# A change to a kernel

A Trainium2 kernel in Tile for eight cores. Each change is traced through the code before it is run; then its result is given, and at the end why.

## The inputs

From the reference program:

~~~python
kernel_name = 'mk_conv_preact_d2_conv_nchw384_80dfd4'
~~~

The reference program's inputs, by name, type and shape, before any split over the cores:

~~~text
x: bfloat16 [1, 384, 192, 192]
L0_conv_w_qkv: bfloat16 [1152, 384]
L0_conv_b_qkv: bfloat16 [1152]
L0_conv_w_dw: bfloat16 [1152, 1, 3, 3]
L0_conv_b_dw: bfloat16 [1152]
L0_conv_w_proj: bfloat16 [384, 384]
L0_conv_b_proj: bfloat16 [384]
L0_conv_temperature: bfloat16 [8, 1, 1]
L0_conv_a1: bfloat16 [1]
L0_conv_a2: bfloat16 [1]
L0_conv_a3: bfloat16 [1]
L0_conv_a4: bfloat16 [1]
L1_conv_w_large: bfloat16 [384, 1, 13, 13]
L1_conv_w_small: bfloat16 [384, 1, 3, 3]
L1_conv_g_l: bfloat16 [384]
L1_conv_b_l: bfloat16 [384]
L1_conv_m_l: bfloat16 [384]
L1_conv_v_l: bfloat16 [384]
L1_conv_g_s: bfloat16 [384]
L1_conv_b_s: bfloat16 [384]
L1_conv_m_s: bfloat16 [384]
L1_conv_v_s: bfloat16 [384]
L1_conv_g_i: bfloat16 [384]
L1_conv_b_i: bfloat16 [384]
L1_conv_m_i: bfloat16 [384]
L1_conv_v_i: bfloat16 [384]
~~~

## The kernel

This version passes the check below. Parts that the changes do not touch are left out, as marked.

~~~python
import numpy as np
import ml_dtypes
from contextlib import ExitStack
from concourse import bass, mybir
from concourse.libnrt import ArmIdentity
from concourse.kernels.custom_comms.operand import get_peer_info
BF = mybir.dt.bfloat16
F32 = mybir.dt.float32
ALU = mybir.AluOpType
ACTF = mybir.ActivationFunctionType
AX = mybir.AxisListType
ET = mybir.EngineType
PSUM = bass.MemoryType.PSUM
SH = ("core_a", "core_b", "hbm")
GROUPS = [list(range(8))]
def input_shard_spec():
    spec = {
        "L1_conv_w_large": (SH, None, None, None),
        "L1_conv_w_small": (SH, None, None, None),
    }
    for k in "lsi":
        for p in "gbmv":
            spec[f"L1_conv_{p}_{k}"] = (SH,)
    return spec
def _consts():
    c = {}
    eye = np.eye(128, dtype=np.float32)
    c["bfc"] = np.concatenate([eye, eye[::-1], np.tile(np.eye(32, dtype=np.float32), (4, 1))], 1).astype(ml_dtypes.bfloat16)
# ... lines 29 to 31 left out
    hm = np.zeros((128, 3, 4), np.float32)
    for i in range(3):
        for p in range(128):
            hm[p, i, (128 * i + p) // 48 - 2 * i] = 1.0
    p = np.arange(128)
    top, bot, rgt = p % 4 < 2, p % 4 >= 2, p >= 88
    msk = np.stack([top, bot, rgt, top | rgt, bot | rgt], 1).astype(np.float32)
    sel = np.zeros((128, 4, 128), np.float32)
    for p in range(128):
        for i in range(4):
            sel[p, i, 32 * i + p % 32] = 1.0
    c["fc"] = np.concatenate([eye, gi.reshape(3, 128, 32).transpose(1, 0, 2).reshape(128, 96), hm.reshape(128, 12),
                              msk, sel.reshape(128, 512)], 1).copy()
    c["gindT"] = ((gi > 0).astype(np.float32).T).reshape(32, 384).copy()
    hi = np.zeros((8, 384), np.float32)
    hi[ch // 48, ch] = 1.0
    c["hind"] = hi
    rm = np.ones((8, 128, 2), np.float32)
    rm[0, :, 0] = 0.0
    rm[7, :, 1] = 0.0
    c["rowmask"] = rm
    gs = np.zeros((8, 32, 4), np.float32)
    for r in range(8):
        for g in range(4):
# ... lines 56 to 58 left out
def kernel(tc, ins, outs):
# ... lines 60 to 62 left out
    pid = nc.partition_id()
    C = {k: nc.inline_tensor(v, name="kc_" + k) for k, v in _consts().items()}
    pa_of = {}
    for k in range(128):
        a = ArmIdentity(k, n=128)
        pa_of[a.logical] = a.pa
    gb = [nc.dram_tensor(f"gb{n}", [8, 96, 1536], BF) for n in range(12)]
    w2d = nc.dram_tensor("w2d", [48, 13824], BF)
    pscr = nc.dram_tensor("pscr", [48, 2], F32)
    dq = [nc.sync, nc.scalar]
    def rsqrt(out, in_, eps):
        nc.vector.tensor_scalar(out=out, in0=in_, scalar1=eps, scalar2=None, op0=ALU.add)
        nc.scalar.activation(out=out, in_=out, func=ACTF.Sqrt)
        nc.vector.reciprocal(out=out, in_=out)
    es = ExitStack()
    with es:
        cp = es.enter_context(tc.tile_pool(name="const", bufs=1))
        xpp = es.enter_context(tc.tile_pool(name="xpp", bufs=1))
        pxs = es.enter_context(tc.tile_pool(name="pxs", bufs=1))
        p1_cm = tc.tile_pool(name="p1", bufs=1)
        p1 = p1_cm.__enter__()
        ps1_cm = tc.tile_pool(name="ps1", bufs=1, space=PSUM)
        ps1 = ps1_cm.__enter__()
        dctr = [0]
        def psd():
            t = ps1.tile([128, 512], F32, name=f"d{dctr[0] % 4}")
            dctr[0] += 1
            return t
        def psb():
            return ps1.tile([128, 512], F32, name="pb")
        xs = [pxs.tile([128, 28, 192], BF, name=f"xs{i}") for i in range(3)]
        for hh in range(2):
            for i in (2, 0, 1):
                dq[(i + hh) % 2].dma_start(
                    out=xs[i][:, 2 + 12 * hh:14 + 12 * hh, :],
                    in_=x[0, 128 * i:128 * i + 128, bass.ds(pid * 24 + 12 * hh, 12), :])
        bfc = cp.tile([128, 288], BF, name="bfc")
        nc.sync.dma_start(out=bfc[:], in_=C["bfc"][:, :])
        ident, flip, eye32 = bfc[:, 0:128], bfc[:, 128:256], bfc[:, 256:288]
        wn = xpp.tile([128, 9, 384], BF, name="xp0")
        nc.sync.dma_start(out=wn[:], in_=ins["L0_conv_w_qkv"][:, :].rearrange("(t p) c -> p t c", p=128))
        fc = cp.tile([128, 753], F32, name="fc")
        nc.sync.dma_start(out=fc[:], in_=C["fc"][:, :])
        identf = fc[:, 0:128]
        gind = fc[:, 128:224].rearrange("p (i g) -> p i g", i=3)
        hm = fc[:, 224:236].rearrange("p (i q) -> p i q", i=3)
        msk = fc[:, 236:241]
        sel = fc[:, 241:753].rearrange("p (i q) -> p i q", i=4)
        wdw = cp.tile([128, 9, 9], BF, name="wdw")
        nc.sync.dma_start(out=wdw[:], in_=ins["L0_conv_w_dw"][:, :, :, :].rearrange("(t p) o a b -> p t (o a b)", p=128))
        for dst, row in ((0, ((pid + 7) % 8) * 24 + 22), (26, ((pid + 1) % 8) * 24)):
            for i in range(3):
                nc.sync.dma_start(out=xs[i][:, dst:dst + 2, :], in_=x[0, 128 * i:128 * i + 128, bass.ds(row, 2), :])
        gindT = cp.tile([32, 3, 128], F32, name="gindT")
        nc.sync.dma_start(out=gindT[:].rearrange("p a b -> p (a b)"), in_=C["gindT"][:, :])
        bq9 = cp.tile([9, 128], BF, name="bq9")
        nc.sync.dma_start(out=bq9[:], in_=ins["L0_conv_b_qkv"][:].rearrange("(t p) -> t p", p=128))
        bd36 = cp.tile([36, 4, 32], BF, name="bd36")
        bd36r = cp.tile([36, 32], BF, name="bd36r")
        nc.sync.dma_start(out=bd36r[:], in_=ins["L0_conv_b_dw"][:].rearrange("(t c) -> t c", c=32))
        nc.gpsimd.tensor_copy(out=bd36[:], in_=bd36r[:].unsqueeze(1).to_broadcast([36, 4, 32]))
        rmask = cp.tile([128, 2], F32, name="rmask")
        nc.sync.dma_start(out=rmask[:], in_=C["rowmask"][bass.ds(pid, 1), :, :].rearrange("o p t -> (o p) t"))
        gsel = cp.tile([32, 4], F32, name="gsel")
        nc.sync.dma_start(out=gsel[:], in_=C["gsel"][bass.ds(pid, 1), :, :].rearrange("o p t -> (o p) t"))
        onesf = cp.tile([128, 128], F32, name="onesf")
        nc.gpsimd.memset(onesf[:], 1.0)
        onesn = cp.tile([128, 128], F32, name="onesn")
        nc.gpsimd.memset(onesn[:], 1.0 / (12 * 36864))
        epsc = cp.tile([128, 1], F32, name="epsc")
        nc.gpsimd.memset(epsc[:], 1e-5)
        eighth = cp.tile([8, 1], F32, name="eighth")
        nc.gpsimd.memset(eighth[:], 0.125)
        st = cp.tile([128, 3, 2], F32, name="st")
        junk = xpp.tile([128, 4608], BF, name="xp2")
        s2 = cp.tile([128, 2, 2], F32, name="s2")
# ... lines 139 to 143 left out
        for i in range(2):
            bns.append(cp.tile([128, 10, 6], F32, name=f"bn{i}"))
# ... lines 146 to 156 left out
        pt = psb()
# ... lines 158 to 160 left out
        sg = cp.tile([1, 64], F32, name="sg")
        nc.vector.tensor_copy(out=sg[:], in_=pt[0:1, 0:64])
        sr = cp.tile([8, 64], F32, name="sr")
        with tc.collective(replica_groups=GROUPS, shared_outs=[sr[:]], sems=1) as cc:
            (rs,) = cc.sems
            inc = cc.remote_dma_broadcast_einops(sr[:], sg[:], remote_sem=rs, repeat="R p c -> S (R p) c")
            cc.wait_inc(rs, inc, acquire=[sr[:]])
        WT = [p1.tile([128, 1152], BF, name=f"WT{i}") for i in range(3)]
        for i in range(3):
# ... lines 170 to 174 left out
        dgb = p1.tile([128, 9, 9, 32], BF, name="dgb")
# ... lines 176 to 178 left out
        bcol = cp.tile([128, 9], F32, name="bcol")
        bd4 = cp.tile([128, 36], F32, name="bd4")
        pt = psb()
# ... lines 182 to 185 left out
        pt = psb()
        for k in range(2):
            nc.tensor.matmul(pt[0:32, k:k + 1], lhsT=sr[:, 32 * k:32 * k + 32], rhs=eighth[:], start=True, stop=True)
        mr = cp.tile([32, 2], F32, name="mr")
        mr2 = cp.tile([32, 2], F32, name="mr2")
# ... lines 191 to 194 left out
        mrc = cp.tile([128, 3, 2], F32, name="mrc")
        pt = psb()
        for i in range(3):
            nc.tensor.matmul(pt[:, 2 * i:2 * i + 2], lhsT=gindT[:, i, :], rhs=mr2[:], start=True, stop=True)
        nc.vector.tensor_copy(out=mrc[:].rearrange("p a b -> p (a b)"), in_=pt[:, 0:6])
        nmb = cp.tile([128, 3], BF, name="nmb")
        nc.vector.tensor_copy(out=nmb[:], in_=mrc[:, :, 0])
        for i in range(3):
            nc.vector.tensor_scalar(out=WT[i][:], in0=WT[i][:], scalar1=mrc[:, i, 1:2], scalar2=None, op0=ALU.mult)
        bq = cp.tile([128, 3, 9], F32, name="bq")
        ml = cp.tile([32, 128], F32, name="ml")
        mx = cp.tile([128, 4], F32, name="mx")
        def own_means():
            nc.vector.tensor_scalar(out=ml[:], in0=onesf[0:32, :], scalar1=mr[:, 0:1], scalar2=None, op0=ALU.mult)
            pt = psb()
            nc.tensor.matmul(pt[:, 0:4], lhsT=ml[:], rhs=gsel[:], start=True, stop=True)
            nc.vector.tensor_copy(out=mx[:], in_=pt[:, 0:4])
        def qkv_bias():
            pt = psb()
            for o in range(9):
                for i in range(3):
                    nc.tensor.matmul(pt[:, o:o + 1], lhsT=WT[i][:, 128 * o:128 * o + 128], rhs=nmb[:, i:i + 1], start=(i == 0), stop=(i == 2))
            nc.vector.tensor_tensor(out=bq[:, 0, :], in0=pt[:, 0:9], in1=bcol[:], op=ALU.add)
            nc.vector.tensor_scalar(out=bq[:, 1, :], in0=bq[:, 0, :], scalar1=rmask[:, 0:1], scalar2=None, op0=ALU.mult)
            nc.vector.tensor_scalar(out=bq[:, 2, :], in0=bq[:, 0, :], scalar1=rmask[:, 1:2], scalar2=None, op0=ALU.mult)
        pq = {}
        qkT = p1.tile([96, 12, 768], BF, name="qkT")
        v = {}
        nsq = p1.tile([128, 6, 4], F32, name="nsq")
        def qkv(o, hooks={}):
            pq[o] = p1.tile([128, 14, 98], BF, name="pq", bufs=4)
            nc.gpsimd.memset(pq[o][:, :, 0:1], 0.0)
            nc.gpsimd.memset(pq[o][:, :, 97:98], 0.0)
            tmp = p1.tile([128, 14, 96], F32, name="pooled", bufs=2)
            for it in range(14):
                pm = ps1.tile([128, 512], F32, name="pm", bufs=3)
                for i in range(3):
                    nc.tensor.matmul(pm[:, 0:384], lhsT=WT[i][:, 128 * o:128 * o + 128],
                                     rhs=xs[i][:, 2 * it:2 * it + 2, :], start=(i == 0), stop=(i == 2))
                nc.vector.tensor_reduce(out=tmp[:, it, :], in_=pm[:, 0:384].rearrange("p (r w t) -> p w r t", r=2, t=2),
                                        axis=AX.XY, op=ALU.max)
                if o == 0 and it == 2:
                    qkv_bias()
                if it in hooks:
                    hooks[it]()
            nc.scalar.activation(out=pq[o][:, 1:13, 1:97], in_=tmp[:, 1:13, :], func=ACTF.Identity, bias=bq[:, 0, o:o + 1])
            nc.scalar.activation(out=pq[o][:, 0, 1:97], in_=tmp[:, 0, :], func=ACTF.Identity, bias=bq[:, 1, o:o + 1], scale=rmask[:, 0:1])
            nc.scalar.activation(out=pq[o][:, 13, 1:97], in_=tmp[:, 13, :], func=ACTF.Identity, bias=bq[:, 2, o:o + 1], scale=rmask[:, 1:2])
        def dw(o, tag="qc", bufs=2):
            ps = [psd() for _ in range(4)]
            for t in range(9):
                dy, dx = divmod(t, 3)
                for j in range(4):
                    for i in range(4):
                        nc.tensor.matmul(ps[i][32 * j:32 * j + 32, 0:288], lhsT=dgb[32 * i:32 * i + 32, o, t, :],
                                         rhs=pq[o][32 * i:32 * i + 32, 3 * j + dy:3 * j + dy + 3, dx:dx + 96],
                                         start=(t == 0), stop=(t == 8))
            d = p1.tile([128, 4, 288], BF, name=tag, bufs=bufs)
            for i in range(4):
                nc.scalar.activation(out=d[:, i, :], in_=ps[i][:, 0:288], func=ACTF.Identity, bias=bd4[:, 4 * o + i:4 * o + i + 1])
            return d
        def dw_qk(o):
            d = dw(o)
            sj = p1.tile([128, 288], BF, name="sj", bufs=2)
            for i in range(4):
                nc.scalar.activation(out=sj[:], in_=d[:, i, :], func=ACTF.Square, accum_out=nsq[:, o, i:i + 1])
            return d
        def tr_qk(o, d):
            for r in range(3):
                pb = psb()
                for i in range(4):
                    nc.tensor.matmul(pb[0:96, 128 * i:128 * i + 128], lhsT=d[:, i, 96 * r:96 * r + 96], rhs=ident, start=True, stop=True)
                nc.vector.tensor_copy(out=qkT[:, 4 * r:4 * r + 4, 128 * o:128 * o + 128].rearrange("p j (i c) -> p j i c", i=4),
                                      in_=pb[0:96, :].rearrange("p (i j c) -> p j i c", i=4, j=4))
        def dw_v(k):
            v[k] = dw(6 + k, "vd", 3)
        ds = {}
        xp = {}
        def load_x(pool, g):
            t = pool.tile([96, 26, 192], BF, name=f"xp{g}")
            nc.gpsimd.memset(t[0:12, 0:2, :], 0.0)
            xc = x[0, bass.ds(pid * 48 + 12 * g, 12), :, :]
            nc.sync.dma_start(out=t[:, 2:26, :], in_=xc.rearrange("c (s h) w -> s c (h w)", s=8))
            nc.sync.dma_start(out=t[12:96, 0:2, :], in_=xc.rearrange("c (s h) w -> s c h w", s=8)[0:7, :, 22:24, :].rearrange("s c h w -> s c (h w)"))
            xp[g] = t
        for o in range(6):
            qkv(o)
            if o >= 1:
                ds[o - 1] = dw_qk(o - 1)
            if o >= 2:
                tr_qk(o - 2, ds.pop(o - 2))
            if o == 0:
                wpn = xpp.tile([128, 3, 384], BF, name="xp1")
                nc.sync.dma_start(out=wpn[:], in_=ins["L0_conv_w_proj"][:, :].rearrange("(t p) c -> p t c", p=128))
                bpr = cp.tile([96, 4], BF, name="bpr")
# ... lines 290 to 293 left out
                tmpr = cp.tile([8, 1], BF, name="tmpr")
                nc.sync.dma_start(out=tmpr[:], in_=ins["L0_conv_temperature"][:, :, :].rearrange("h a b -> h (a b)"))
                hind = cp.tile([8, 3, 128], F32, name="hind")
                nc.sync.dma_start(out=hind[:].rearrange("p a b -> p (a b)"), in_=C["hind"][:, :])
                acol = cp.tile([128, 4], BF, name="acol")
                for k in range(4):
                    nc.sync.dma_start(out=acol[:, k:k + 1], in_=ins[f"L0_conv_a{k + 1}"][:].partition_broadcast(128))
                P = [cp.tile([96, 13, 96], BF, name=f"P{g}") for g in range(4)]
                for g in range(4):
                    nc.gpsimd.memset(P[g][0:12, 0, :], 0.0)
                wl = cp.tile([48, 169], BF, name="wl")
                nc.sync.dma_start(out=wl[:], in_=ins["L1_conv_w_large"][:, :, :, :].rearrange("c o a b -> c (o a b)"))
                ws = cp.tile([48, 9], BF, name="ws")
                nc.sync.dma_start(out=ws[:], in_=ins["L1_conv_w_small"][:, :, :, :].rearrange("c o a b -> c (o a b)"))
                bnp = cp.tile([48, 3, 4], BF, name="bnp")
# ... lines 309 to 311 left out
            if o == 1:
                load_x(xpp, 0)
                load_x(xpp, 2)
                bs = cp.tile([48, 3], F32, name="bs")
                rsqrt(bs[:], bnp[:, :, 3], 1e-5)
                nc.vector.tensor_tensor(out=bs[:], in0=bs[:], in1=bnp[:, :, 0], op=ALU.mult)
                bsh = cp.tile([48, 3], F32, name="bsh")
                nc.vector.tensor_tensor(out=bsh[:], in0=bs[:], in1=bnp[:, :, 2], op=ALU.mult)
                nc.vector.tensor_tensor(out=bsh[:], in0=bnp[:, :, 1], in1=bsh[:], op=ALU.subtract)
                scol = cp.tile([48, 2], F32, name="scol")
                nc.vector.tensor_reduce(out=scol[:, 0:1], in_=bsh[:], axis=AX.X, op=ALU.add)
                wf = p1.tile([48, 13, 13], F32, name="wf")
# ... lines 324 to 327 left out
                wz = p1.tile([48, 29, 32], BF, name="wz")
# ... lines 329 to 331 left out
                for cq in range(4):
                    w2 = xpp.tile([48, 8, 27, 16], BF, name="xp1")
# ... lines 334 to 337 left out
                srow = cp.tile([128, 48, 2], F32, name="srow")
                nc.sync.dma_start(out=srow[:], in_=pscr[:, :].partition_broadcast(128))
                wts = []
                for gq in range(4):
                    w = cp.tile([128, 12, 384], BF, name=f"wt{gq}")
# ... lines 343 to 346 left out
                WpT = [p1.tile([128, 384], BF, name=f"WpT{i}") for i in range(3)]
                for i in range(3):
                    pt = psb()
                    for t in range(3):
                        nc.tensor.matmul(pt[:, 128 * t:128 * t + 128], lhsT=wpn[:, t, 128 * i:128 * i + 128], rhs=ident, start=True, stop=True)
                    nc.scalar.copy(out=WpT[i][:].rearrange("p (g S c) -> p g S c", S=8, g=4), in_=pt[:, 0:384].rearrange("p (S g c) -> p g S c", S=8, g=4))
                load_x(xpp, 1)
            if o == 2:
                own_means()
        def f5():
            ds[5] = dw_qk(5)
        QS = [[0, 1, 2], [0, 1, 2, 3], [1, 2, 3]]
        def compress(dst, i, src):
            for n, q in enumerate(QS[i]):
                if n == 0:
                    nc.vector.tensor_scalar(out=dst, in0=src[:, 48 * q:48 * q + 48], scalar1=hm[:, i, q:q + 1], scalar2=None, op0=ALU.mult)
                else:
                    nc.vector.scalar_tensor_tensor(out=dst, in0=src[:, 48 * q:48 * q + 48], scalar=hm[:, i, q:q + 1], in1=dst, op0=ALU.mult, op1=ALU.add)
        pay = p1.tile([128, 150], F32, name="pay")
        rS = p1.tile([128, 8, 150], F32, name="rS")
        def gram():
            pb = psb()
            for i in range(4):
                nc.tensor.matmul(pb[:, 0:6], lhsT=sel[:, i, :], rhs=nsq[:, :, i], start=(i == 0), stop=(i == 3))
            nc.scalar.copy(out=pay[:, 144:150], in_=pb[:, 0:6])
            for i in range(3):
                pb = psd()
                for t in range(12):
                    nc.tensor.matmul(pb[:, 0:192], lhsT=qkT[:, t, 128 * i:128 * i + 128],
                                     rhs=qkT[:, t, 384 + 96 * i:384 + 96 * i + 192], start=(t == 0), stop=(t == 11))
                compress(pay[:, 48 * i:48 * i + 48], i, pb)
            with tc.collective(replica_groups=GROUPS, shared_outs=[rS[:]], sems=1) as cc:
                (rs,) = cc.sems
                inc = cc.remote_dma_broadcast_einops(rS[:], pay[:], remote_sem=rs, repeat="R p f -> S p R f")
                cc.wait_inc(rs, inc, acquire=[rS[:]])
        Af = p1.tile([128, 3, 384], BF, name="Af")
        nc.gpsimd.memset(Af[:], 0.0)
        GS = [range(0, 5), range(3, 9), range(7, 12)]
        prs = [(t, g) for t in range(3) for g in GS[t]]
        A4 = p1.tile([128, 16, 128], BF, name="A4")
        def attn():
            tot = p1.tile([128, 150], F32, name="tot")
            nc.vector.tensor_reduce(out=tot[:], in_=rS[:].rearrange("p r f -> p f r"), axis=AX.X, op=ALU.add)
            rn = p1.tile([128, 6], F32, name="rn")
            nc.scalar.activation(out=rn[:], in_=tot[:, 144:150], func=ACTF.Sqrt)
            nc.vector.tensor_scalar(out=rn[:], in0=rn[:], scalar1=1e-12, scalar2=None, op0=ALU.max)
            nc.vector.reciprocal(out=rn[:], in_=rn[:])
            tmpf = p1.tile([8, 1], F32, name="tmpf")
            nc.vector.tensor_copy(out=tmpf[:], in_=tmpr[:])
            yield
            pb = psb()
            for i in range(3):
                nc.tensor.matmul(pb[:, i:i + 1], lhsT=hind[:, i, :], rhs=tmpf[:], start=True, stop=True)
            rqt = p1.tile([128, 3], F32, name="rqt")
            nc.vector.tensor_tensor(out=rqt[:], in0=pb[:, 0:3], in1=rn[:, 0:3], op=ALU.mult)
            yield
            kr = psb()
            for i in range(3):
                dk = p1.tile([128, 128], F32, name=f"dk{i}")
                nc.vector.tensor_scalar(out=dk[:], in0=identf, scalar1=rn[:, 3 + i:4 + i], scalar2=None, op0=ALU.mult)
                nc.tensor.matmul(kr[:, 128 * i:128 * i + 128], lhsT=onesf[:], rhs=dk[:], start=True, stop=True)
            acf = p1.tile([128, 4], F32, name="acf")
            nc.vector.tensor_copy(out=acf[:], in_=acol[:])
            yield
            krc = p1.tile([128, 3, 48], F32, name="krc")
            at = p1.tile([128, 3, 48], F32, name="at")
            for i in range(3):
                compress(krc[:, i, :], i, kr[:, 96 * i:96 * i + 192])
                if i < 2:
                    yield
                nc.vector.scalar_tensor_tensor(out=at[:, i, :], in0=tot[:, 48 * i:48 * i + 48], scalar=rqt[:, i:i + 1],
                                               in1=krc[:, i, :], op0=ALU.mult, op1=ALU.mult)
            m8 = p1.tile([128, 3, 40], F32, name="m8")
            wk = [p1.tile([128, 48], F32, name=f"wk{i}") for i in range(3)]
            ng = p1.tile([128, 3], F32, name="ng")
            e = p1.tile([128, 3, 48], F32, name="e")
            for r in range(5):
                yield
                for i in range(3):
                    cur = at[:, i, :] if r == 0 else wk[i][:]
                    nc.vector.max(out=m8[:, i, 8 * r:8 * r + 8], in_=cur)
                    if r < 4:
                        nc.vector.match_replace(out=wk[i][:], in_to_replace=m8[:, i, 8 * r:8 * r + 8], in_values=cur, imm_value=-1e30)
                if r == 0:
                    nc.vector.tensor_scalar(out=ng[:], in0=m8[:, :, 0], scalar1=-1.0, scalar2=None, op0=ALU.mult)
                    for i in range(3):
                        nc.scalar.activation(out=e[:, i, :], in_=at[:, i, :], func=ACTF.Exp, bias=ng[:, i:i + 1])
            wg = p1.tile([1, 1], F32, name="wg")
            nc.scalar.activation(out=wg[:], in_=e[0:1, 2, 0:1], func=ACTF.Gelu)
            su = p1.tile([128, 3, 4], F32, name="su")
            em = [[p1.tile([128, 48], F32, name=f"em{i}{k}") for k in range(4)] for i in range(3)]
            for i in range(3):
                yield
                for k, kk in enumerate((24, 32, 36, 38)):
                    nc.vector.scalar_tensor_tensor(out=em[i][k][:], in0=at[:, i, :], scalar=m8[:, i, kk - 1:kk], in1=e[:, i, :],
                                                   op0=ALU.is_ge, op1=ALU.mult, accum_out=su[:, i, k:k + 1])
            nc.vector.reciprocal(out=su[:], in_=su[:])
            nc.vector.tensor_tensor(out=su[:], in0=su[:], in1=acf[:].unsqueeze(1).to_broadcast([128, 3, 4]), op=ALU.mult)
            for i in range(3):
                yield
                nc.vector.tensor_scalar(out=em[i][0][:], in0=em[i][0][:], scalar1=su[:, i, 0:1], scalar2=None, op0=ALU.mult)
                for k in range(1, 4):
                    nc.vector.scalar_tensor_tensor(out=em[i][0][:], in0=em[i][k][:], scalar=su[:, i, k:k + 1], in1=em[i][0][:], op0=ALU.mult, op1=ALU.add)
                yield
                for n, q in enumerate(QS[i]):
                    dst = Af[:, i, 48 * (2 * i + q):48 * (2 * i + q) + 48]
                    if n % 2:
                        nc.scalar.activation(out=dst, in_=em[i][0][:], func=ACTF.Copy, scale=hm[:, i, q:q + 1])
                    else:
                        nc.vector.tensor_scalar(out=dst, in0=em[i][0][:], scalar1=hm[:, i, q:q + 1], scalar2=None, op0=ALU.mult)
        def attn_t():
            for b4 in range(4):
                pb = psd()
                for n in range(4):
                    t, g = prs[4 * b4 + n]
                    for j in range(4):
                        nc.tensor.matmul(pb[32 * j:32 * j + 32, 128 * n:128 * n + 128], lhsT=Af[:, t, 32 * g:32 * g + 32], rhs=ident, start=True, stop=True)
                dst = A4[:, 4 * b4:4 * b4 + 4, :].rearrange("p a b -> p (a b)")
                if b4 % 2:
                    nc.scalar.copy(out=dst, in_=pb[:])
                else:
                    nc.vector.tensor_copy(out=dst, in_=pb[:])
        def chain(*fs):
            for f in fs:
                f()
        gen = attn()
        def step(n=1):
            for _ in range(n):
                next(gen, None)
        def hooks(first, extra):
            h = {it: step for it in range(first, 14)}
            for it, f in extra.items():
                h[it] = (lambda f, old: lambda: chain(f, old))(f, h.get(it, lambda: None))
            return h
        qkv(6, {2: f5, 4: lambda: tr_qk(4, ds.pop(4)), 7: lambda: tr_qk(5, ds.pop(5)), 9: gram})
        qkv(7, hooks(1, {4: lambda: dw_v(0)}))
        qkv(8, hooks(0, {4: lambda: dw_v(1)}))
        step(99)
        attn_t()
        dw_v(2)
        bpf = p1.tile([96, 4], F32, name="bpf")
        nc.vector.tensor_copy(out=bpf[:], in_=bpr[:])
        gl = [p1.tile([128, 1152], BF, name="pq", bufs=4) for i in range(3)]
        pja = p1.tile([96, 4, 1152], BF, name="qkT")
        pj = [pja[:, g, :] for g in range(4)]
        for t in range(3):
            pss = [psd() for _ in range(4)] if t % 2 == 0 else [ps1.tile([128, 512], F32, name="pm", bufs=3) for _ in range(3)] + [psb()]
            gs = list(GS[t])
            for g in gs:
                for j in range(4):
                    nc.tensor.matmul(pss[j][:, 0:288], lhsT=A4[32 * j:32 * j + 32, prs.index((t, g)), :],
                                     rhs=v[g // 4][32 * j:32 * j + 32, g % 4, :], start=(g == gs[0]), stop=(g == gs[-1]))
            for j in range(4):
                nc.scalar.activation(out=gl[t][:, 288 * j:288 * j + 288], in_=pss[j][:, 0:288], func=ACTF.Gelu)
        with tc.collective(replica_groups=GROUPS, shared_outs=[t[:] for t in P], sems=4) as cc:
            inc = {}
            for g in range(4):
                for a in range(3):
                    pb = psd()
                    for i in range(3):
                        nc.tensor.matmul(pb[0:96, 0:384], lhsT=WpT[i][:, 96 * g:96 * g + 96],
# ... lines 508 to 513 left out
            for g in range(4):
                cc.wait_inc(cc.sems[g], inc[g], acquire=[P[g][:]])
        warm = cp.tile([1, 2], F32, name="warm")
        nc.scalar.activation(out=warm[:, 0:1], in_=pj[3][0:1, 1151:1152], func=ACTF.Sqrt, scale=0.0)
        ps1_cm.__exit__(None, None, None)
        p1_cm.__exit__(None, None, None)
        p2 = es.enter_context(tc.tile_pool(name="p2", bufs=1, reuse_waits="tile"))
        ps2 = es.enter_context(tc.tile_pool(name="ps2", bufs=1, space=PSUM, reuse_waits="tile"))
        def ps():
            return ps2.tile([128, 512], F32, name="ps", bufs=8)
# ... lines 524 to 526 left out
        ev = [0]
        def evac(dst, src):
            ev[0] += 1
            if ev[0] % 3 == 0:
                nc.vector.tensor_copy(out=dst, in_=src)
            else:
                nc.scalar.copy(out=dst, in_=src)
        def add(g):
            t = pxs.tile([96, 7, 208, 4], BF, name=f"xs{g % 3}")
# ... lines 536 to 548 left out
        def squares(g):
            cl = p2.tile([96, 5], F32, name=f"cols{g}")
            cols[g] = cl
            sqd = p2.tile([96, 2304], BF, name="sqj")
            xx = x2[g]
            pv = P[g][:, 1:13, :].rearrange("p a b -> p (a b)")
            nc.scalar.activation(out=pv, in_=pv, func=ACTF.Identity, accum_out=cl[:, 0:1])
            def sq(ap, n, k):
                o = sqd[:, 0:n * ap.shape[2]].rearrange("p (a b) -> p a b", a=n)
                nc.scalar.activation(out=o, in_=ap, func=ACTF.Square, accum_out=cl[:, k:k + 1])
# ... lines 559 to 562 left out
        def stats(g):
            pb = ps()
            nc.tensor.matmul(pb[:, 0:5], lhsT=onesn[0:96, :], rhs=cols[g][:], start=True, stop=True)
            t = p2.tile([128, 8], F32, name=f"st{g}")
# ... lines 567 to 570 left out
            mp = p2.tile([128, 5], F32, name=f"mp{g}")
# ... lines 572 to 574 left out
            br = p2.tile([128, 12], F32, name=f"br{g}")
            nc.vector.scalar_tensor_tensor(out=br[:], in0=srow[:, 12 * g:12 * g + 12, 1], scalar=t[:, 6:7], in1=srow[:, 12 * g:12 * g + 12, 0], op0=ALU.mult, op1=ALU.add)
            st[g] = (t, br, mp)
        STEPS = [(0, 0), (0, 1), (0, 2), (1, 0), (1, 2), (2, 0), (2, 2), (3, 0), (3, 2), (4, 0), (4, 2), (5, 0), (5, 2), (6, 0),
                 (1, 1), (2, 1), (3, 1), (4, 1), (5, 1)]
        def transposes(g, s0, s1):
            if s0 == 0:
                xT[g] = p2.tile([128, 12, 51, 12], BF, name="xT", bufs=2)
# ... lines 583 to 595 left out
        def pads(g):
# ... lines 597 to 599 left out
            nc.gpsimd.tensor_copy(out=xt[:, :, 0:51:50, :], in_=mean.unsqueeze(2).unsqueeze(3).to_broadcast([128, 12, 2, 12]))
            def plus(eng, ap, m):
                eng.tensor_scalar(out=ap, in0=ap, scalar1=m, scalar2=None, op0=ALU.add)
            plus(nc.vector, xt[:, :, 1, 0:11], mp[:, 0:1])
# ... lines 604 to 608 left out
        def conv(g):
            t, br, _ = st[g]
            yt = p2.tile([128, 12, 3, 8, 12], BF, name="y", bufs=2)
            for c in range(12):
                pb = ps()
                for kk in range(5):
                    nc.tensor.matmul(pb[:, 0:288], lhsT=wts[g][:, c, 64 * kk:64 * kk + 128],
                                     rhs=xT[g][:, c, kk:kk + 47:2, :], start=(kk == 0), stop=(kk == 4))
                yo = yt[:, :, :, :, c].rearrange("p j a s -> p s a j")
                yi = pb[:, 0:288].rearrange("p (s a j) -> p s a j", s=8, a=3)
                nc.scalar.activation(out=yo, in_=yi, func=ACTF.Identity, scale=t[:, 3:4], bias=br[:, c:c + 1])
            y[g] = yt
        def back(g, a):
            o = p2.tile([96, 8, 192], BF, name="o", bufs=3)
# ... lines 623 to 633 left out
        def oview(r, g, a):
            return out[0, 48 * r + 12 * g:48 * r + 12 * g + 12, :, :].rearrange("c (s a h) w -> a s c (h w)", s=8, a=3)[a]
        def send(g):
            def slots(pool, nm):
                t = pool.tile([128, 3, 1536], BF, name=nm)
                return [t[0:96, k, :] for k in range(3)]
# ... lines 640 to 648 left out
            def dest(a, r):
                return sl[ns * a + r - 1] if r <= ns else gb[3 * g + a][r, :, :]
            shared = list(sl) + ([gb[3 * g + a][:, :, :] for a in range(3)] if ns < 7 else [])
            with tc.collective(replica_groups=GROUPS, shared_outs=shared, sems=3, alternate_barrier_sems=True) as cc:
                def receive(arm, a):
                    acq = [dest(a, r) for r in range(1, ns + 1)] + ([gb[3 * g + a][:, :, :]] if ns < 7 else [])
                    tot_inc = sum(bin(get_peer_info(pa_of[arm.logical + r], arm.pa).peer_dma_mask).count("1") for r in range(1, 8))
                    cc.wait_inc(cc.sems[a], tot_inc, acquire=acq)
                    for r in range(1, 8):
                        nc.sync.dma_start(out=oview(r, g, a), in_=dest(a, r) if r <= ns else gb[3 * g + a][r, :, :].rearrange("(s c) e -> s c e", s=8))
                for a in range(3):
                    of = back(g, a)[:].rearrange("p h w -> p (h w)")
                    for arm in tc.SwitchCoreId([ET.Pool, ET.SP], n=128):
                        rank = arm.logical % 8
                        if rank == 0:
                            nc.sync.dma_start(out=oview(0, g, a), in_=of)
                            if a == 0:
                                cc.wait_entry_barrier(synchronizes=shared)
                            else:
                                receive(arm, a - 1)
# ... lines 669 to 694 left out
~~~

## The check

Each version is built for the chip and then run in the instruction-level simulator with its race detector on. The run must end, and the outputs must be finite and agree with the reference within bounds. A version can fail by a data race, a semaphore race, a deadlock, NaN or inf, wrong values, a read of memory that it has not written, or a refusal by the build. The simulator fills memory that was never written with NaN and refuses most reads of bytes that still belong to an earlier tile. Tile gives a tile its slot at its first write; tiles of one tag take their slots in the order in which the code first writes them, while other ready work may be reordered; a deadlock over slots is found when the kernel is built. The race detector takes semaphore waits and drains, with what follows from them, as order. Queue order serves between TensorE's matmuls and transposes, except in the row-tile case below; on another engine it does not order a compute instruction's write after an earlier compute instruction's read, whatever the distance. It also counts as data races, when nothing orders them, two engines on one PSUM bank and 32-partition quadrant, reads included; two matmuls from different row tiles of one tiling mode into one bank and quadrant; and two Pool instructions in which different Q7 cores both read or both write the same 16 partitions, the cores being counted from each operand's start partition. A wait on an engine's compute instruction covers its earlier compute instructions. Most reads of SBUF or PSUM bytes last written under another tensor's name are refused, padding included.

## Change 1, to the kernel above

~~~diff
--- before.py
+++ after.py
@@ -40,8 +40,12 @@
     for p in range(128):
         for i in range(4):
             sel[p, i, 32 * i + p % 32] = 1.0
+    s48 = np.zeros((128, 3, 48), np.float32)
+    for i in range(3):
+        for q in range(128):
+            s48[q, i, (128 * i + q) % 48] = 1.0
     c["fc"] = np.concatenate([eye, gi.reshape(3, 128, 32).transpose(1, 0, 2).reshape(128, 96), hm.reshape(128, 12),
-                              msk, sel.reshape(128, 512)], 1).copy()
+                              msk, s48.reshape(128, 144), sel.reshape(128, 512)], 1).copy()
     c["gindT"] = ((gi > 0).astype(np.float32).T).reshape(32, 384).copy()
     hi = np.zeros((8, 384), np.float32)
     hi[ch // 48, ch] = 1.0
@@ -101,13 +105,14 @@
         ident, flip, eye32 = bfc[:, 0:128], bfc[:, 128:256], bfc[:, 256:288]
         wn = xpp.tile([128, 9, 384], BF, name="xp0")
         nc.sync.dma_start(out=wn[:], in_=ins["L0_conv_w_qkv"][:, :].rearrange("(t p) c -> p t c", p=128))
-        fc = cp.tile([128, 753], F32, name="fc")
+        fc = cp.tile([128, 897], F32, name="fc")
         nc.sync.dma_start(out=fc[:], in_=C["fc"][:, :])
         identf = fc[:, 0:128]
         gind = fc[:, 128:224].rearrange("p (i g) -> p i g", i=3)
         hm = fc[:, 224:236].rearrange("p (i q) -> p i q", i=3)
         msk = fc[:, 236:241]
-        sel = fc[:, 241:753].rearrange("p (i q) -> p i q", i=4)
+        sel48 = fc[:, 241:385].rearrange("p (i q) -> p i q", i=3)
+        sel = fc[:, 385:897].rearrange("p (i q) -> p i q", i=4)
         wdw = cp.tile([128, 9, 9], BF, name="wdw")
         nc.sync.dma_start(out=wdw[:], in_=ins["L0_conv_w_dw"][:, :, :, :].rearrange("(t p) o a b -> p t (o a b)", p=128))
         for dst, row in ((0, ((pid + 7) % 8) * 24 + 22), (26, ((pid + 1) % 8) * 24)):
@@ -221,12 +226,12 @@
         qkT = p1.tile([96, 12, 768], BF, name="qkT")
         v = {}
         nsq = p1.tile([128, 6, 4], F32, name="nsq")
-        def qkv(o, hooks={}):
+        def qkv(o, hooks={}, halo=False):
             pq[o] = p1.tile([128, 14, 98], BF, name="pq", bufs=4)
             nc.gpsimd.memset(pq[o][:, :, 0:1], 0.0)
             nc.gpsimd.memset(pq[o][:, :, 97:98], 0.0)
             tmp = p1.tile([128, 14, 96], F32, name="pooled", bufs=2)
-            for it in range(14):
+            for it in (range(14) if halo else range(1, 13)):
                 pm = ps1.tile([128, 512], F32, name="pm", bufs=3)
                 for i in range(3):
                     nc.tensor.matmul(pm[:, 0:384], lhsT=WT[i][:, 128 * o:128 * o + 128],
@@ -238,8 +243,24 @@
                 if it in hooks:
                     hooks[it]()
             nc.scalar.activation(out=pq[o][:, 1:13, 1:97], in_=tmp[:, 1:13, :], func=ACTF.Identity, bias=bq[:, 0, o:o + 1])
+            if not halo:
+                exch(o)
+                return
             nc.scalar.activation(out=pq[o][:, 0, 1:97], in_=tmp[:, 0, :], func=ACTF.Identity, bias=bq[:, 1, o:o + 1], scale=rmask[:, 0:1])
             nc.scalar.activation(out=pq[o][:, 13, 1:97], in_=tmp[:, 13, :], func=ACTF.Identity, bias=bq[:, 2, o:o + 1], scale=rmask[:, 1:2])
+        def exch(o):
+            for arm in tc.SwitchCoreId([ET.Pool], n=128):
+                rank = arm.logical % 8
+                tot_inc = 0
+                for q, row, slot in ((rank - 1, 1, 1), (rank + 1, 12, 0)):
+                    if 0 <= q < 8:
+                        peer = pa_of[arm.logical - rank + q]
+                        info = get_peer_info(arm.pa, peer)
+                        pcc.remote_dma(hal[:, o, slot, :], pq[o][:, row, 1:97], remote_sem=pcc.sems[o],
+                                       pid=info.peer_pid, routing_id=info.peer_routing_id, dma_engine_mask=info.peer_dma_mask)
+                        tot_inc += bin(get_peer_info(peer, arm.pa).peer_dma_mask).count("1")
+                pcc.wait_inc(pcc.sems[o], tot_inc, acquire=[hal[:, o, :, :]])
+            nc.gpsimd.tensor_copy(out=pq[o][:, 0:14:13, 1:97], in_=hal[:, o, :, :])
         def dw(o, tag="qc", bufs=2):
             ps = [psd() for _ in range(4)]
             for t in range(9):
@@ -264,12 +285,17 @@
                 pb = psb()
                 for i in range(4):
                     nc.tensor.matmul(pb[0:96, 128 * i:128 * i + 128], lhsT=d[:, i, 96 * r:96 * r + 96], rhs=ident, start=True, stop=True)
-                nc.vector.tensor_copy(out=qkT[:, 4 * r:4 * r + 4, 128 * o:128 * o + 128].rearrange("p j (i c) -> p j i c", i=4),
+                nc.scalar.copy(out=qkT[:, 4 * r:4 * r + 4, 128 * o:128 * o + 128].rearrange("p j (i c) -> p j i c", i=4),
                                       in_=pb[0:96, :].rearrange("p (i j c) -> p j i c", i=4, j=4))
         def dw_v(k):
             v[k] = dw(6 + k, "vd", 3)
         ds = {}
         xp = {}
+        hal = cp.tile([128, 8, 2, 96], BF, name="hal")
+        nc.gpsimd.memset(hal[:], 0.0)
+        rS = p1.tile([128, 8, 150], F32, name="rS")
+        pcc_cm = tc.collective(replica_groups=GROUPS, shared_outs=[hal[:], rS[:]], sems=9)
+        pcc = pcc_cm.__enter__()
         def load_x(pool, g):
             t = pool.tile([96, 26, 192], BF, name=f"xp{g}")
             nc.gpsimd.memset(t[0:12, 0:2, :], 0.0)
@@ -353,6 +379,22 @@
                 load_x(xpp, 1)
             if o == 2:
                 own_means()
+                HP = [(k, i) for i in range(3) for k in range(3) if abs(k - i) < 2]
+                HM = p1.tile([128, 7, 128], F32, name="HM")
+                for h0, h1 in ((0, 4), (4, 7)):
+                    pt = psd()
+                    for n, (k, i) in enumerate(HP[h0:h1]):
+                        nc.tensor.matmul(pt[:, 128 * n:128 * n + 128], lhsT=hind[:, k, :], rhs=hind[:, i, :], start=True, stop=True)
+                    nc.scalar.copy(out=HM[:, h0:h1, :].rearrange("p a b -> p (a b)"), in_=pt[:, 0:128 * (h1 - h0)])
+                tmpf = p1.tile([8, 1], F32, name="tmpf")
+                nc.gpsimd.tensor_copy(out=tmpf[:], in_=tmpr[:])
+                pt = psb()
+                for i in range(3):
+                    nc.tensor.matmul(pt[:, i:i + 1], lhsT=hind[:, i, :], rhs=tmpf[:], start=True, stop=True)
+                tq = p1.tile([128, 3], F32, name="tq")
+                nc.scalar.copy(out=tq[:], in_=pt[:, 0:3])
+                acf = p1.tile([128, 4], F32, name="acf")
+                nc.gpsimd.tensor_copy(out=acf[:], in_=acol[:])
         def f5():
             ds[5] = dw_qk(5)
         QS = [[0, 1, 2], [0, 1, 2, 3], [1, 2, 3]]
@@ -363,7 +405,6 @@
                 else:
                     nc.vector.scalar_tensor_tensor(out=dst, in0=src[:, 48 * q:48 * q + 48], scalar=hm[:, i, q:q + 1], in1=dst, op0=ALU.mult, op1=ALU.add)
         pay = p1.tile([128, 150], F32, name="pay")
-        rS = p1.tile([128, 8, 150], F32, name="rS")
         def gram():
             pb = psb()
             for i in range(4):
@@ -375,85 +416,85 @@
                     nc.tensor.matmul(pb[:, 0:192], lhsT=qkT[:, t, 128 * i:128 * i + 128],
                                      rhs=qkT[:, t, 384 + 96 * i:384 + 96 * i + 192], start=(t == 0), stop=(t == 11))
                 compress(pay[:, 48 * i:48 * i + 48], i, pb)
-            with tc.collective(replica_groups=GROUPS, shared_outs=[rS[:]], sems=1) as cc:
-                (rs,) = cc.sems
-                inc = cc.remote_dma_broadcast_einops(rS[:], pay[:], remote_sem=rs, repeat="R p f -> S p R f")
-                cc.wait_inc(rs, inc, acquire=[rS[:]])
+            inc = pcc.remote_dma_broadcast_einops(rS[:], pay[:], remote_sem=pcc.sems[8], repeat="R p f -> S p R f")
+            pcc.wait_inc(pcc.sems[8], inc, acquire=[rS[:]])
         Af = p1.tile([128, 3, 384], BF, name="Af")
         nc.gpsimd.memset(Af[:], 0.0)
         GS = [range(0, 5), range(3, 9), range(7, 12)]
         prs = [(t, g) for t in range(3) for g in GS[t]]
         A4 = p1.tile([128, 16, 128], BF, name="A4")
         def attn():
-            tot = p1.tile([128, 150], F32, name="tot")
-            nc.vector.tensor_reduce(out=tot[:], in_=rS[:].rearrange("p r f -> p f r"), axis=AX.X, op=ALU.add)
+            for n in (4, 2, 1):
+                nc.gpsimd.tensor_tensor(out=rS[:, 0:n, :], in0=rS[:, 0:n, :], in1=rS[:, n:2 * n, :], op=ALU.add)
+            tot = rS[:, 0, :]
             rn = p1.tile([128, 6], F32, name="rn")
             nc.scalar.activation(out=rn[:], in_=tot[:, 144:150], func=ACTF.Sqrt)
             nc.vector.tensor_scalar(out=rn[:], in0=rn[:], scalar1=1e-12, scalar2=None, op0=ALU.max)
             nc.vector.reciprocal(out=rn[:], in_=rn[:])
-            tmpf = p1.tile([8, 1], F32, name="tmpf")
-            nc.vector.tensor_copy(out=tmpf[:], in_=tmpr[:])
+            rk = p1.tile([128, 3, 48], F32, name="rk")
+            for i in range(3):
+                nc.gpsimd.tensor_scalar(out=rk[:, i, :], in0=sel48[:, i, :], scalar1=rn[:, 3 + i:4 + i], scalar2=None, op0=ALU.mult)
             yield
-            pb = psb()
+            rqt = p1.tile([128, 3], F32, name="rqt")
+            nc.vector.tensor_tensor(out=rqt[:], in0=tq[:], in1=rn[:, 0:3], op=ALU.mult)
+            yield
+            kb = psb()
             for i in range(3):
-                nc.tensor.matmul(pb[:, i:i + 1], lhsT=hind[:, i, :], rhs=tmpf[:], start=True, stop=True)
-            rqt = p1.tile([128, 3], F32, name="rqt")
-            nc.vector.tensor_tensor(out=rqt[:], in0=pb[:, 0:3], in1=rn[:, 0:3], op=ALU.mult)
+                ks = [k for k in range(3) if abs(k - i) < 2]
+                for k in ks:
+                    nc.tensor.matmul(kb[:, 48 * i:48 * i + 48], lhsT=HM[:, HP.index((k, i)), :], rhs=rk[:, k, :], start=(k == ks[0]), stop=(k == ks[-1]))
             yield
-            kr = psb()
-            for i in range(3):
-                dk = p1.tile([128, 128], F32, name=f"dk{i}")
-                nc.vector.tensor_scalar(out=dk[:], in0=identf, scalar1=rn[:, 3 + i:4 + i], scalar2=None, op0=ALU.mult)
-                nc.tensor.matmul(kr[:, 128 * i:128 * i + 128], lhsT=onesf[:], rhs=dk[:], start=True, stop=True)
-            acf = p1.tile([128, 4], F32, name="acf")
-            nc.vector.tensor_copy(out=acf[:], in_=acol[:])
-            yield
-            krc = p1.tile([128, 3, 48], F32, name="krc")
             at = p1.tile([128, 3, 48], F32, name="at")
             for i in range(3):
-                compress(krc[:, i, :], i, kr[:, 96 * i:96 * i + 192])
-                if i < 2:
-                    yield
                 nc.vector.scalar_tensor_tensor(out=at[:, i, :], in0=tot[:, 48 * i:48 * i + 48], scalar=rqt[:, i:i + 1],
-                                               in1=krc[:, i, :], op0=ALU.mult, op1=ALU.mult)
+                                               in1=kb[:, 48 * i:48 * i + 48], op0=ALU.mult, op1=ALU.mult)
             m8 = p1.tile([128, 3, 40], F32, name="m8")
             wk = [p1.tile([128, 48], F32, name=f"wk{i}") for i in range(3)]
-            ng = p1.tile([128, 3], F32, name="ng")
             e = p1.tile([128, 3, 48], F32, name="e")
+            es = p1.tile([128, 3, 40], F32, name="es")
+            def bc(ap, n):
+                return ap.to_broadcast([128, 3, n])
             for r in range(5):
-                yield
                 for i in range(3):
+                    yield
                     cur = at[:, i, :] if r == 0 else wk[i][:]
                     nc.vector.max(out=m8[:, i, 8 * r:8 * r + 8], in_=cur)
                     if r < 4:
                         nc.vector.match_replace(out=wk[i][:], in_to_replace=m8[:, i, 8 * r:8 * r + 8], in_values=cur, imm_value=-1e30)
                 if r == 0:
-                    nc.vector.tensor_scalar(out=ng[:], in0=m8[:, :, 0], scalar1=-1.0, scalar2=None, op0=ALU.mult)
-                    for i in range(3):
-                        nc.scalar.activation(out=e[:, i, :], in_=at[:, i, :], func=ACTF.Exp, bias=ng[:, i:i + 1])
+                    nc.gpsimd.tensor_tensor(out=e[:], in0=at[:], in1=bc(m8[:, :, 0:1], 48), op=ALU.subtract)
+                    nc.scalar.activation(out=e[:], in_=e[:], func=ACTF.Exp)
+            yield
+            nc.vector.tensor_tensor(out=es[:], in0=m8[:], in1=bc(m8[:, :, 0:1], 40), op=ALU.subtract)
+            nc.scalar.activation(out=es[:], in_=es[:], func=ACTF.Exp)
             wg = p1.tile([1, 1], F32, name="wg")
-            nc.scalar.activation(out=wg[:], in_=e[0:1, 2, 0:1], func=ACTF.Gelu)
+            nc.scalar.activation(out=wg[:], in_=es[0:1, 2, 0:1], func=ACTF.Gelu)
+            KK = (24, 32, 36, 38)
+            gk = [p1.tile([128, 3, 48], F32, name=f"gk{k}") for k in range(4)]
+            for k in range(4):
+                nc.vector.tensor_tensor(out=gk[k][:], in0=at[:], in1=bc(m8[:, :, KK[k] - 1:KK[k]], 48), op=ALU.is_ge)
+            yield
             su = p1.tile([128, 3, 4], F32, name="su")
-            em = [[p1.tile([128, 48], F32, name=f"em{i}{k}") for k in range(4)] for i in range(3)]
-            for i in range(3):
-                yield
-                for k, kk in enumerate((24, 32, 36, 38)):
-                    nc.vector.scalar_tensor_tensor(out=em[i][k][:], in0=at[:, i, :], scalar=m8[:, i, kk - 1:kk], in1=e[:, i, :],
-                                                   op0=ALU.is_ge, op1=ALU.mult, accum_out=su[:, i, k:k + 1])
+            for k in range(4):
+                nc.vector.tensor_reduce(out=su[:, :, k], in_=es[:, :, 0:KK[k]], axis=AX.X, op=ALU.add)
             nc.vector.reciprocal(out=su[:], in_=su[:])
             nc.vector.tensor_tensor(out=su[:], in0=su[:], in1=acf[:].unsqueeze(1).to_broadcast([128, 3, 4]), op=ALU.mult)
+            yield
+            for k in range(4):
+                eng = nc.gpsimd if k % 2 else nc.vector
+                eng.tensor_tensor(out=gk[k][:], in0=gk[k][:], in1=bc(su[:, :, k:k + 1], 48), op=ALU.mult)
+            nc.vector.tensor_tensor(out=gk[0][:], in0=gk[0][:], in1=gk[2][:], op=ALU.add)
+            nc.gpsimd.tensor_tensor(out=gk[1][:], in0=gk[1][:], in1=gk[3][:], op=ALU.add)
+            yield
+            nc.vector.tensor_tensor(out=gk[0][:], in0=gk[0][:], in1=gk[1][:], op=ALU.add)
+            nc.vector.tensor_tensor(out=e[:], in0=e[:], in1=gk[0][:], op=ALU.mult)
+            yield
             for i in range(3):
-                yield
-                nc.vector.tensor_scalar(out=em[i][0][:], in0=em[i][0][:], scalar1=su[:, i, 0:1], scalar2=None, op0=ALU.mult)
-                for k in range(1, 4):
-                    nc.vector.scalar_tensor_tensor(out=em[i][0][:], in0=em[i][k][:], scalar=su[:, i, k:k + 1], in1=em[i][0][:], op0=ALU.mult, op1=ALU.add)
-                yield
-                for n, q in enumerate(QS[i]):
-                    dst = Af[:, i, 48 * (2 * i + q):48 * (2 * i + q) + 48]
-                    if n % 2:
-                        nc.scalar.activation(out=dst, in_=em[i][0][:], func=ACTF.Copy, scale=hm[:, i, q:q + 1])
-                    else:
-                        nc.vector.tensor_scalar(out=dst, in0=em[i][0][:], scalar1=hm[:, i, q:q + 1], scalar2=None, op0=ALU.mult)
+                q0, nq = QS[i][0], len(QS[i])
+                c0 = 48 * (2 * i + q0)
+                nc.vector.tensor_tensor(out=Af[:, i, c0:c0 + 48 * nq].rearrange("p (q d) -> p q d", q=nq),
+                                        in0=e[:, i, :].unsqueeze(1).to_broadcast([128, nq, 48]),
+                                        in1=hm[:, i, q0:q0 + nq].unsqueeze(2).to_broadcast([128, nq, 48]), op=ALU.mult)
         def attn_t():
             for b4 in range(4):
                 pb = psd()
@@ -462,7 +503,7 @@
                     for j in range(4):
                         nc.tensor.matmul(pb[32 * j:32 * j + 32, 128 * n:128 * n + 128], lhsT=Af[:, t, 32 * g:32 * g + 32], rhs=ident, start=True, stop=True)
                 dst = A4[:, 4 * b4:4 * b4 + 4, :].rearrange("p a b -> p (a b)")
-                if b4 % 2:
+                if b4 < 3:
                     nc.scalar.copy(out=dst, in_=pb[:])
                 else:
                     nc.vector.tensor_copy(out=dst, in_=pb[:])
@@ -474,13 +515,14 @@
             for _ in range(n):
                 next(gen, None)
         def hooks(first, extra):
-            h = {it: step for it in range(first, 14)}
+            h = {it: lambda: step(2) for it in range(first, 14)}
             for it, f in extra.items():
                 h[it] = (lambda f, old: lambda: chain(f, old))(f, h.get(it, lambda: None))
             return h
-        qkv(6, {2: f5, 4: lambda: tr_qk(4, ds.pop(4)), 7: lambda: tr_qk(5, ds.pop(5)), 9: gram})
-        qkv(7, hooks(1, {4: lambda: dw_v(0)}))
-        qkv(8, hooks(0, {4: lambda: dw_v(1)}))
+        qkv(6, {1: lambda: tr_qk(4, ds.pop(4)), 6: f5, 9: lambda: tr_qk(5, ds.pop(5)), 12: gram})
+        qkv(7, hooks(4, {6: lambda: dw_v(0)}))
+        qkv(8, hooks(0, {9: lambda: dw_v(1)}), halo=True)
+        pcc_cm.__exit__(None, None, None)
         step(99)
         attn_t()
         dw_v(2)
~~~

### Trace

1. The hunks, in order.
 - `_consts` inserts `s48` (144 columns) into `fc`, which grows from 753 to 897 columns in `cp`. `sel` moves to 385:897.
 - `qkv` gains `halo`. Without it, `it` runs 1..12 and `exch(o)` fills rows 0 and 13.
 - `exch` uses `hal`, `pcc.sems[o]`, remote DMAs and a Pool copy.
 - `tr_qk` evacuates `pb` on ScalarE.
 - `hal` is new in `cp`. `rS` is declared earlier. `pcc` opens with 9 semaphores.
 - At `o == 2`: new `HM` and `tq`, with `tmpf` and `acf` moved there. Banks `d*` and `pb` are used.
 - `gram` uses `pcc.sems[8]`.
 - `attn` is rewritten: `rk`, `es` and `gk*` come in; `tot`, `dk*`, `krc`, `ng` and `em*` go.
 - `attn_t` engine choice, `hooks`, the hook schedule and the `pcc` exit change.

2. `fc` columns: 128 + 96 + 12 + 5 = 241, then 144 gives 385, then 512 gives 897. The concatenation order is msk, s48, sel, so the views match. Closed by that sum.

3. Halo geometry. Rank 3 sends row 1 to rank 2 slot 1, and row 12 to rank 4 slot 0. Rank 4's slot 0 becomes its row 0, the row just above its own first; rank 2's slot 1 becomes row 13. Rank 0 skips q = -1, so its slot 0 keeps the zero of `nc.gpsimd.memset(hal[:], 0.0)`; rank 7 keeps slot 1 zero. The old `rmask` scaling also gave zero there. Values agree.

4. Do the increments match the wait? Each `o` in 0..7 has its own `pcc.sems[o]`. Rank 3 sums the masks of ranks 2 and 4, and ranks 0 and 7 sum one. The wait asks for the whole total, so no partial set of arrivals meets it. `sems[8]` serves only `rS`. Nine semaphores cover indices 0..8.

5. Are unwritten `tmp` rows read? Without halo, rows 0 and 13 are unwritten, and the function returns before the two activations that read them. The remaining read is `tmp[:, 1:13, :]`. For `o = 8`, `halo=True` writes all 14. The hooks of `qkv(6)`, 1, 6, 9 and 12, lie inside 1..12. In `qkv(7)` key 13 is never reached, and the hooks of `qkv(8)` drain the rest.

6. Can `pq` reuse overtake a send? With four slots, `pq[4]` takes the slot of `pq[0]`, whose rows 1 and 12 are sources of remote DMAs inside an open collective. The copy into rows 0 and 13 touches different bytes from the sent rows. Whether the send's local completion counts among the accessors that release the tile is builder behaviour that the printed lines do not show; this stays a residual risk.

7. `HM` and `kb`. `HP` has 7 pairs; the first bank takes 4 × 128 = 512 fp32, one full bank, the second 384. `HM[(k,i)][q,p]` is 1 for equal heads, so `kb[p,j]` sums `rk` over the one channel of that head with remainder j, which is the key norm wanted. Head 2 spans channels 96..143 and needs k = 0 and 1 for i = 0; pair (2,0) shares no head. `hind` is loaded at `o == 0`, before this use.

8. Is `kb` alive when another `pb` tile is first written? Between its matmuls and the `at` reads stands one yield; the hooks there are `step` and `dw_v`, which takes `psd` banks. No `psb()` falls between. The `at` operation has one PSUM tensor input, which the Trainium skill's PSUM page allows.

9. Softmax. `es` sums the top 24, 32, 36 and 38 values out of the 40 sorted ones, equal to the masked sums barring ties. Broadcast shapes are [128,3,48], [128,3,40], [128,3,4] and [128,nq,48]. For i = 2, c0 = 240 and nq = 3 end at 384. Pool operands `rS`, `e`, `gk`, `rk`, `tmpf` and `hal` are SBUF, so no Pool access to PSUM. The in-place `rS` adds keep every core on its own partitions.

10. Space. While `cp`, `xpp`, `pxs` and `p1` are open together, bytes per partition from printed tiles are:
 - `pxs`: 3 × 10752 = 32256.
 - `xpp`: three tags at 9984 = 29952.
 - `cp`: `wt` 36864, `P` 9984, `fc` 3588, `hal` 3072, `gindT` 1536, `hind` 1536, and all other printed tiles 5086. That makes 61666.
 - `p1`, large: `WT` 6912, `dgb` 5184, `qkT` 18432, `pq` 10976, `pooled` 10752, `qc` 4608, `vd` 6912, `sj` 1152, `wf` and `wz` 2532, `WpT` 2304, `HM` 3584, `pay` 600, `rS` 4800, `Af` 2304, `A4` 4096: 85148.
 - `p1`, small: `rk` 576, `at` 576, `m8` 480, `wk` 576, `e` 576, `es` 480, `gk` 2304, `nsq` 96, others 136: 5800.

 `p1` is 90948, and the total is 214822.

11. Against what limit? The Trainium skill's SBUF page gives 224 KiB active per partition on trn2, about 208 KiB usable after the 16 KiB descriptor scratch: 212992 bytes. The printed tiles exceed that by 1830. For the passing version, subtract `hal` 3072, `fc` 576, and the `p1` change: 6956 added (`HM`, `tq`, `rk`, `es`, `gk`) less 5028 removed (`tot`, `dk`, `krc`, `ng`, `em`) = 1928. That gives 209246, which fits with 3746 bytes left, consistent with its passing. Tiles in left-out lines can only add.

12. Could lifetimes save the sum? `HM` has its own name in a pool with `bufs=1`, and so has each `gk`; none shares a tag with a removed tile. `p1` closes only after the projection, and `hal` sits in `cp`, which never closes. The `pq` and `qkT` tags are already reused by `gl` and `pja`. Nothing lowers the sum.

13. Weighing. The exchange, the key-norm matmuls and the softmax come out right. The `pq` send reuse is possible but unshown. The space excess is independent of schedule and is met at the build, before any run. Its doubt is the exact usable limit, which the skill gives as approximate. The forecast is a refusal by the build for lack of SBUF space.

Verdict before the run: the build refuses it (chance of passing: 27 in 100).

### Result

The version was refused by the build.

~~~text
ValueError: Not enough space for pool "p1" with 89.03125 kb per partition, max_allocated=0 in MemoryType.SB. There was 83.6875 kb per partition left
Pool allocated at kernel.py:99
~~~

## Trying a fix

Steps 10 to 12 found it: pool "p1" needs 89.03125 kb and 83.6875 are left, 5472 bytes too few. Sharing dead slots, "A4" with "qkT" and one `gk` tile with "HM", frees 6400; `hal` belongs in `p1`, since `cp` never closes and would squeeze `p2`.

~~~diff
--- before.py
+++ after.py
@@ -292,5 +292,5 @@
         ds = {}
         xp = {}
-        hal = cp.tile([128, 8, 2, 96], BF, name="hal")
+        hal = p1.tile([128, 8, 2, 96], BF, name="hal")
         nc.gpsimd.memset(hal[:], 0.0)
         rS = p1.tile([128, 8, 150], F32, name="rS")
@@ -423,5 +423,5 @@
         GS = [range(0, 5), range(3, 9), range(7, 12)]
         prs = [(t, g) for t in range(3) for g in GS[t]]
-        A4 = p1.tile([128, 16, 128], BF, name="A4")
+        A4 = p1.tile([128, 16, 128], BF, name="qkT")
         def attn():
             for n in (4, 2, 1):
@@ -471,7 +471,8 @@
             nc.scalar.activation(out=wg[:], in_=es[0:1, 2, 0:1], func=ACTF.Gelu)
             KK = (24, 32, 36, 38)
-            gk = [p1.tile([128, 3, 48], F32, name=f"gk{k}") for k in range(4)]
+            gt = p1.tile([128, 12, 48], F32, name="HM")
+            gk = [gt[:, 3 * k:3 * k + 3, :] for k in range(4)]
             for k in range(4):
-                nc.vector.tensor_tensor(out=gk[k][:], in0=at[:], in1=bc(m8[:, :, KK[k] - 1:KK[k]], 48), op=ALU.is_ge)
+                nc.vector.tensor_tensor(out=gk[k], in0=at[:], in1=bc(m8[:, :, KK[k] - 1:KK[k]], 48), op=ALU.is_ge)
             yield
             su = p1.tile([128, 3, 4], F32, name="su")
@@ -483,10 +484,10 @@
             for k in range(4):
                 eng = nc.gpsimd if k % 2 else nc.vector
-                eng.tensor_tensor(out=gk[k][:], in0=gk[k][:], in1=bc(su[:, :, k:k + 1], 48), op=ALU.mult)
-            nc.vector.tensor_tensor(out=gk[0][:], in0=gk[0][:], in1=gk[2][:], op=ALU.add)
-            nc.gpsimd.tensor_tensor(out=gk[1][:], in0=gk[1][:], in1=gk[3][:], op=ALU.add)
+                eng.tensor_tensor(out=gk[k], in0=gk[k], in1=bc(su[:, :, k:k + 1], 48), op=ALU.mult)
+            nc.vector.tensor_tensor(out=gk[0], in0=gk[0], in1=gk[2], op=ALU.add)
+            nc.gpsimd.tensor_tensor(out=gk[1], in0=gk[1], in1=gk[3], op=ALU.add)
             yield
-            nc.vector.tensor_tensor(out=gk[0][:], in0=gk[0][:], in1=gk[1][:], op=ALU.add)
-            nc.vector.tensor_tensor(out=e[:], in0=e[:], in1=gk[0][:], op=ALU.mult)
+            nc.vector.tensor_tensor(out=gk[0], in0=gk[0], in1=gk[1], op=ALU.add)
+            nc.vector.tensor_tensor(out=e[:], in0=e[:], in1=gk[0], op=ALU.mult)
             yield
             for i in range(3):
~~~

The pools before `p2` fit with 928 bytes to spare. `A4` is first written after the last `qkT` read in `gram` and last read before `pja` is written; the `gk` tile is first written after the last `HM` matmul, so neither slot order can deadlock. The main risk is what the refusal hid: the long-open `pcc`, its sends inside arms, the reuse of `pq` sources, and the space of `p2`, beside a larger `fc`. Chance of passing: 66 in 100.

The patched version passed the check.

The run confirms that the patched version fits and passes; it was not run on a chip. The patch cures the fault for the check and keeps the whole change. It gives up separate slots: `gk` waits for the last use of `HM`, and `A4` for that of `qkT`. No run tested moving `hal` to `p1` alone, or showed `p2` short. That `pja` is written after `A4` is read rests on left-out lines.

## Why change 1 failed

The rule, from the message and the code: a pool holds for its whole life, for every tag, `bufs` slots the size of the tag's largest tile, and pools that are open together must fit together. What protected these lines before the change was a small slack. The change takes 3648 bytes more in `cp` and, rounded to 32 bytes, 1920 more in `p1`, 5568 in all, so the earlier kernel had about 96 bytes to spare.

On a chip. The build refuses this version, so no program exists and nothing reaches a chip.

The trace in hindsight. The forecast was right, and by the real cause: steps 10 and 11 decided it by adding the open pools.

Step 11 is false where the passing version "fits with 3746 bytes left": a growth of 5568 against a shortfall of 5472 leaves about 96. Step 10 is false for `pxs`: `add` asks for `pxs.tile([96, 7, 208, 4], BF, name=f"xs{g % 3}")`, 11648 bytes under the same three tags, so that pool takes 34944 bytes, not 32256. The 1830 of step 11 is therefore 2688 too low: the printed tiles exceed 212992 by 4518. Step 10's `p1` sum of 90948 is 220 below the message's figure in bytes, 91168; rounding each slot to 32 bytes, the four slots of `pq` included, gives all 220.

The message does not print the usable limit. With 34944 for `pxs`, the 85696 bytes left agree with a limit of about 208 KiB. Step 6's question about the `pq` sends could not be answered by the refused build; the patched version keeps those sends and passed.

To carry over. When a change adds constants and named tiles to pools that are open together, sum the growth per tag against the slack, and remember that a tag holds all its slots, one or several, until its pool closes.
